# A change to a kernel

A Trainium2 kernel in raw Bass. Each change is traced through the code before it is run; then its result is given, and at the end why.

## The inputs

From the reference program:

~~~python
kernel_name = 'mk_gnn_preln_d2_gnn_r8_225e76'
~~~

The reference program's inputs, by name, type and shape:

~~~text
x: float32 [6250, 256]
src: int32 [200000]
dst: int32 [200000]
edge_attr_96: float32 [200000, 96]
L0_gnn_W_rel: float32 [256, 512]
L0_gnn_b_rel: float32 [512]
L0_gnn_W_root: float32 [256, 512]
L0_gnn_W_ih: float32 [2048, 512]
L0_gnn_W_hh: float32 [2048, 512]
L0_gnn_b_ih: float32 [2048]
L0_gnn_b_hh: float32 [2048]
L0_gnn_W_fc: float32 [512, 256]
L0_gnn_b_fc: float32 [256]
L1_gnn_u: float32 [8, 64]
L1_gnn_W1: float32 [608, 1024]
L1_gnn_b1: float32 [1024]
L1_gnn_W2: float32 [1024, 256]
L1_gnn_b2: float32 [256]
~~~

## The kernel

This version passes the check below. Parts that the changes do not touch are left out, as marked.

~~~python
import concourse.bass as bass
from concourse import mybir
from contextlib import ExitStack
N, E = 6250, 200000
D, F, H, G3, Z = 256, 96, 512, 3, 1024
P = 128
NT = -(-N // P)
NPAD = NT * P
J = 8
UNIT = P * J
NU = -(-E // UNIT)
UPI = 4
EPAD = NU * UNIT
K = 30
NR = 2
SB = 400
NB = E // SB
LNG = 7
RING = 4
BANKS = 3
HSCALE = 1024.0
# ... lines 22 to 24 left out
PAIRS = NU + NT
assert NU == UPI * NT and NT % LNG == 0 and E % SB == 0
def build(nc, x, src, dst, edge, wrel, brel, wroot, wih, bih, bhh, wfc, bfc, u0, w1, b1, w2, b2, out):
    f32, f16, i32, i16, u32 = (mybir.dt.float32, mybir.dt.float16, mybir.dt.int32, mybir.dt.int16,
                               mybir.dt.uint32)
    ALU, ACT, AX = mybir.AluOpType, mybir.ActivationFunctionType, mybir.AxisListType
    ds = bass.ds
    hsplit = nc.dram_tensor("hsplit", (NPAD, 2 * D), f16).ap()
    with ExitStack() as ctx:
# ... lines 34 to 37 left out
        def sem(name):
            return ctx.enter_context(nc.semaphore(name))
        Wrel = sb("Wrel", [P, 2, H], f32)
        Wroot = sb("Wroot", [P, 2, H], f32)
        Wih = sb("Wih", [P, 4, G3, H], f32)
        Wfc = sb("Wfc", [P, 4, D], f32)
        W1h = sb("W1h", [P, 2, Z], f32)
        W1e = sb("W1e", [F, 3, Z], f32)
        W2 = sb("W2", [P, 8, D], f32)
# ... lines 47 to 50 left out
        bfc_r = sb("bfc_r", [P, D], f32)
        b2_r = sb("b2_r", [P, D], f32)
        u_c = sb("u_c", [64, 1], f32)
        ident = sb("ident", [P, P], f32)
        node = sb("node", [P, NT], f32)
        base = sb("base", [P, NT + 1], f32)
        col = sb("col", [P, P], f32)
        dtab = sb("dtab", [P, NU * J], i16)
# ... lines 59 to 61 left out
        hasany = sb("hasany", [P, NT], f32)
        rcnt = sb("rcnt", [P, NT], f32)
        blk = sb("blk", [P, NT], f32)
        blku = sb("blku", [P, NT], u32)
        blo = sb("blo", [P, NR, NT], f32)
        bhi = sb("bhi", [P, NR, NT], f32)
        brow = sb("brow", [P, NR, NT], u32)
        bnow = sb("bnow", [P, NR], u32)
        tab = sb("tab", [1, NU + 1], i32)
        flags = sb("flags", [1, 2], i32)
        agg = sb("agg", [P, NT + 1, D], f32)
        rows = [sb(f"rows{q}", [P, J, 2 * D], f16) for q in range(2)]
        hot = sb("hot", [P, RING, J, P], f16)
        xblk = [sb(f"xblk{r}", [P, K, F], f32) for r in range(NR)]
        xneg = sb("xneg", [P, K, F], f32)
        mask = sb("mask", [P, NR, K], f32)
        neg = sb("neg", [P, NR, K], f32)
        part = sb("part", [P, 2, 2, F], f32)
        feat = sb("feat", [P, 3, F], f32)
        xa = sb("xa", [P, D], f32)
        aggs = sb("aggs", [P, D], f32)
        ahT = sb("ahT", [P, 4, P], f32)
        h1T = sb("h1T", [P, 4, P], f32)
        gio = sb("gio", [P, G3, 4, P], f32)
        hlT = sb("hlT", [P, 4, P], f32)
        xf = sb("xf", [P, D], f32)
        x2 = sb("x2", [P, D], f32)
        h2 = sb("h2", [P, D], f32)
        h2T = sb("h2T", [P, 2, P], f32)
        featT = sb("featT", [F, 3, P], f32)
        zT = sb("zT", [P, 8, P], f32)
        ob = sb("ob", [P, D], f32)
        rs = sb("rs", [P, NT], f32)
        nm = sb("nm", [P, NT], f32)
        st = sb("st", [P, LNG, 6], f32)
        mv = sb("mv", [P, LNG, 2], f32)
        lna = sb("lna", [P, LNG], f32)
        lnb = sb("lnb", [P, LNG], f32)
        lny = sb("lny", [P, LNG], f32)
        rs2 = sb("rs2", [P, 1], f32)
# ... lines 102 to 124 stand in the diff
        fl = xneg_row[0:1, 2500:2506]
        cntt = xneg_row[:, 2600:2600 + NT]
# ... lines 127 to 136 stand in the diff
        pTA = pb("pTA", [P, 4, P], f32)
        pT23 = pb("pT23", [P, 512], f32)
        pF = pb("pF", [P, 512], f32)
        pB = [pb(f"pB{q}", [P, 4, P], f32) for q in range(2)]
        pFE, pT2 = pF[:, 0:D], pT23[:, 0:D]
        l_w, l_x, l_d, l_e, l_c = sem("l_w"), [sem("l_x0"), sem("l_x1")], sem("l_d"), sem("l_e"), sem("l_c")
        consts = sem("consts")
        pd = sem("pd")
        erow_ready, ends_ready, ends_copied = sem("erow_ready"), sem("ends_ready"), sem("ends_copied")
        coarse_ready = sem("coarse_ready")
# ... lines 147 to 152 stand in the diff
        tab_ready = sem("tab_ready")
        lnchain = sem("lnchain")
        idx_in = [sem(f"idx_in{q}") for q in range(UPI)]
        rows_in = [sem("rows_in0"), sem("rows_in1")]
        hot_ready, pair_done, added = sem("hot_ready"), sem("pair_done"), sem("added")
        bidx = sem("bidx")
        blk_in = [sem("blk_in0"), sem("blk_in1")]
        blk_used = [sem("blk_used0"), sem("blk_used1")]
        mask_ready, neg_done, neg_used, feat_ready = sem("mask_ready"), sem("neg_done"), sem("neg_used"), sem("feat_ready")
        fchain = sem("fchain")
        mchain = sem("mchain")
        xa_in, xf_in, stored = sem("xa_in"), sem("xf_in"), sem("stored")
        sc_hg = sem("sc_hg")
        sc_h, te_T, sc_T, te_A, sc_A = sem("sc_h"), sem("te_T"), sem("sc_T"), sem("te_A"), sem("sc_A")
        te_B, sc_B, ve_c, sc_tc, ve_hl = sem("te_B"), sem("sc_B"), sem("ve_c"), sem("sc_tc"), sem("ve_hl")
        te_FC, ve_x2, ve_ln, sc_h2, te_T2, sc_T2 = (sem("te_FC"), sem("ve_x2"), sem("ve_ln"), sem("sc_h2"),
                                                    sem("te_T2"), sem("sc_T2"))
        te_T3, sc_T3, te_D, sc_D, te_E, ve_res, ve_out = (sem("te_T3"), sem("sc_T3"), sem("te_D"), sem("sc_D"),
                                                          sem("te_E"), sem("ve_res"), sem("ve_out"))
        lchain, rchain, schain = sem("lchain"), sem("rchain"), sem("schain")
        r_idx, r_clear, r_in, rdchain = sem("r_idx"), sem("r_clear"), sem("r_in"), sem("rdchain")
        block = ctx.enter_context(nc.Block())
        ADDED0 = 2
        DONE0 = RING
        turn = sem("turn")
        def alone(eng):
            eng.sem_inc(turn, 1)
        def first(n):
            return isinstance(n, int) and n == 0
        def tile_of(ap, t):
            return ap[:, ds(t, 1)]
        def ended(eng, u):
            return eng.value_load(tab[0:1, ds(u, 1)], min_val=0, max_val=NT)
# ... lines 186 to 190 left out
            body(NT - 1, True, True, True, True)
            body(NT, False, True, True, True)
            body(NT + 1, False, False, True, True)
            body(NT + 2, False, False, False, True)
        def run(eng, body):
            steps = schedule(body)
            next(steps)
            with eng.Fori(3, NT - 1) as i:
                body(i, True, True, True, True)
            for _ in steps:
                pass
        @block.sync
        def _(sp):
            sp.dma_start(erow_i, dst[0:E].rearrange("(b s) -> s b", s=SB)[SB - 1:SB, :],
                         allow_slow_non_contiguous=True).then_inc(l_e, 16)
            for g in range(2):
                sp.dma_start(xg[g], x[g * LNG * P:(g + 1) * LNG * P, :].rearrange("(t p) d -> p t d", p=P)).then_inc(l_x[g], 16)
            sp.dma_start(d32.rearrange("p (u j) -> p u j", j=J), dst.rearrange("(u p j) -> p u j", p=P, j=J)).then_inc(l_d, 16)
# ... lines 209 to 232 stand in the diff
                        sp.wait_ge(rows_in[q % 2], 16 * J * (2 * i + q // 2 + 1))
                        sp.dma_start(sidx[:, q, :], src[ds((i * UPI + UPI + q) * UNIT, UNIT), :]
                                     .rearrange("(p j) o -> p (j o)", j=J)).then_inc(idx_in[q], 16)
                next_sources(0)
                if E_:
                    sp.wait_ge(ve_out, i - 2)
                    sp.dma_start(out[ds((i - 3) * P, P), :], ob[:, :]).then_inc(stored, 16)
                next_sources(1)
                if T and not (isinstance(i, int) and i == NT):
                    sp.wait_ge(te_T, i)
                    sp.dma_start(xa[:, :], x[ds(i * P, P), :]).then_inc(xa_in, 16)
                next_sources(2)
                next_sources(3)
                if B and not (isinstance(i, int) and i == NT + 1):
                    sp.wait_ge(ve_x2, i - 1)
                    sp.dma_start(xf[:, :], x[ds((i - 1) * P, P), :]).then_inc(xf_in, 16)
            run(sp, body)
            redo = sp.value_load(flags[0:1, 0:1], min_val=0, max_val=1)
            sp.wait_ge(stored, 16 * NT)
            with sp.If(redo):
                with sp.Fori(0, NT) as t:
                    sp.wait_ge(te_T, t + NT)
                    sp.wait_ge(ve_out, t + NT)
                    sp.dma_start(xa[:, :], x[ds(t * P, P), :]).then_inc(xa_in, 16)
                    sp.dma_start(xf[:, :], x[ds(t * P, P), :]).then_inc(xf_in, 16)
                    sp.wait_ge(ve_out, t + NT + 1)
                    sp.dma_start(out[ds(t * P, P), :], ob[:, :]).then_inc(stored, 16)
                    sp.wait_ge(stored, (t + NT + 1) * 16)
                    alone(sp)
        @block.gpsimd
        def _(pool):
            def const(ins):
                ins.then_inc(consts, 1)
            const(nc.gpsimd.iota(node[:, :], [[P, NT]], 0, 1, allow_small_or_imprecise_dtypes=True))
            const(nc.gpsimd.iota(base[:, :], [[P, NT + 1]], 0, 0, allow_small_or_imprecise_dtypes=True))
            const(nc.gpsimd.iota(col[:, :], [[1, P]], 0, 0, allow_small_or_imprecise_dtypes=True))
            const(nc.gpsimd.memset(ident[:, :], 0.0))
# ... lines 270 to 280 stand in the diff
                if t >= SLOTS:
                    pool.wait_ge(fine_used, t - SLOTS + 1)
# ... lines 283 to 288 stand in the diff
            def gather_blocks(r, f):
                if not first(f):
                    pool.wait_ge(blk_used[r], f)
                nc.gpsimd.tensor_copy(bnow[:, r:r + 1], tile_of(brow[:, r, :], f)).then_inc(bidx, 1)
                pool.wait_ge(bidx, 2 * f + r + 1)
                alone(pool)
                pool.indirect_dma_start(xblk[r][:, :, :].rearrange("p k f -> p (k f)"), None, edge,
                                        bass.IndirectOffsetOnAxis(ap=bnow[:, r:r + 1], axis=0),
                                        bounds_check=E - K, oob_is_err=False).then_inc(blk_in[r], 16)
            def body(i, units, T, B, E_):
                if units:
                    for q in range(UPI):
                        if q == 2 and T:
                            gather_blocks(1, i - 1)
                        pool.wait_ge(idx_in[q], (i + 1) * 16)
                        if not (isinstance(i, int) and i == 0 and q < 2):
                            u2 = i * UPI + q - 2
                            pool.wait_ge(pair_done, ended(pool, u2 + 1) + (u2 + 1 + DONE0))
                            alone(pool)
                        for j in range(J):
                            pool.indirect_dma_start(rows[q % 2][:, j, :], None, hsplit,
# ... lines 310 to 317 left out
            most = pool.value_load(flags[0:1, 1:2], min_val=0, max_val=E)
            with pool.If(redo):
# ... lines 320 to 322 left out
                pool.indirect_dma_start(xblk[0][:, :, :].rearrange("p k f -> p (k f)"), None, edge,
                                        bass.IndirectOffsetOnAxis(ap=bnow[:, 0:1], axis=0),
                                        bounds_check=E - K, oob_is_err=False).then_inc(r_in, 16)
                pool.wait_ge(r_in, 16)
                alone(pool)
                with pool.Fori(0, NT):
                    with pool.Fori(0, most, K):
# ... lines 330 to 333 left out
                        pool.indirect_dma_start(xblk[0][:, :, :].rearrange("p k f -> p (k f)"), None, edge,
                                                bass.IndirectOffsetOnAxis(ap=rxu, axis=0),
                                                bounds_check=E - K, oob_is_err=False).then_inc(r_in, 16)
        @block.scalar
        def _(act):
            def copy(o, i, scale=1.0):
                return nc.scalar.activation(o, i, ACT.Copy, scale=scale)
            act.dma_start(u_c[:, :], u0).then_inc(l_c, 16)
            act.dma_start(w1u, w1[D + 3 * F:D + 3 * F + 64, :]).then_inc(l_c, 16)
            act.dma_start(brel_c[:, :], brel).then_inc(l_c, 16)
            act.dma_start(gb[:, :], bih).then_inc(l_c, 16)
            act.dma_start(gb2[:, :], bhh).then_inc(l_c, 16)
            act.dma_start(b1_c[:, :], b1).then_inc(l_c, 16)
            def write_h(g):
                act.wait_ge(ln_split, g + 1)
                act.dma_start(hsplit[g * LNG * P:(g + 1) * LNG * P, :].rearrange("(t p) d -> p t d", p=P),
                              hs[g % 2]).then_inc(h_out[g % 2], 16)
            for g in range(NT // LNG):
                act.wait_ge(ln_stats, g + 1)
                if g >= 2:
                    act.wait_ge(h_out[g % 2], 16 * (g // 2))
# ... lines 355 to 364 stand in the diff
            act.wait_ge(tab_ready, 1)
            BITES = 4
            def shift_block(n, r, q):
                if q == 0:
                    act.wait_ge(mask_ready, 2 * n + r + 1)
                    act.wait_ge(blk_in[r], 16 * (n + 1))
                    if not (first(n) and r == 0):
                        act.wait_ge(neg_used, 2 * n + r)
                step = -(-K // BITES)
                for k in range(q * step, min(K, (q + 1) * step)):
                    last = nc.scalar.activation(xneg[:, k, :], xblk[r][:, k, :], ACT.Identity,
                                                bias=neg[:, r, k:k + 1])
                if q == BITES - 1:
                    last.then_inc(neg_done, 1)
            def stage_h(n, t, sums):
                act.wait_ge(xa_in, 16 * (n + 1))
                if not first(n):
                    act.wait_ge(te_T, n)
                nc.scalar.activation(xa[:, :], xa[:, :], ACT.Relu, bias=tile_of(nm, t), scale=tile_of(rs, t))
                if sums is not None:
                    act.wait_ge(added, sums)
                copy(aggs[:, :], agg[:, ds(t, 1), :].rearrange("p o d -> p (o d)"), 1.0 / HSCALE).then_inc(sc_h, 1)
            def stage_T(n):
# ... lines 388 to 390 left out
                copy(ahT[:, :, :], pTA[:, :, :]).then_inc(sc_T, 1)
            def stage_A(n):
# ... lines 393 to 395 left out
                for m in range(4):
                    last = nc.scalar.activation(h1T[:, m, :], pTA[:, m, :], ACT.Relu, bias=brel_c[:, m:m + 1])
                last.then_inc(sc_A, 1)
            def stage_B(n, m):
# ... lines 400 to 402 left out
                for g, (row, func) in enumerate(((0, ACT.Sigmoid), (2, ACT.Tanh), (3, ACT.Sigmoid))):
                    last = nc.scalar.activation(gio[:, g, m, :], pB[m % 2][:, g, :], func,
                                                bias=gb[:, 4 * row + m:4 * row + m + 1])
                last.then_inc(sc_B, 1)
            def stage_tc(n):
                act.wait_ge(ve_c, n + 1)
                nc.scalar.activation(gio[:, 0, :, :], gio[:, 1, :, :], ACT.Tanh).then_inc(sc_tc, 1)
            def stage_T3(n):
# ... lines 411 to 413 left out
                copy(featT[:, :, :], pT23[0:F, 0:3 * P].rearrange("p (c n) -> p c n", c=3)).then_inc(sc_T3, 1)
            def stage_h2(n):
# ... lines 416 to 418 left out
                nc.scalar.activation(h2[:, :], x2[:, :], ACT.Relu, bias=nm2[:, :], scale=rs2[:, :]).then_inc(sc_h2, 1)
            def stage_T2(n):
# ... lines 421 to 423 left out
                copy(h2T[:, :, :], pT2.rearrange("p (k n) -> p k n", k=2)).then_inc(sc_T2, 1)
            def stage_D(n, g):
# ... lines 426 to 428 left out
                for m in range(4):
                    last = nc.scalar.activation(zT[:, 4 * g + m, :], pB[g][:, m, :], ACT.Relu,
                                                bias=b1_c[:, 4 * g + m:4 * g + m + 1])
                last.then_inc(sc_D, 1)
            def body(i, units, T, B, E_):
# ... lines 434 to 442 left out
                if T:
                    whole = PAIRS + 2 + ADDED0 if not units else ended(act, i * UPI + 1) + (i * UPI + 2 + ADDED0)
# ... lines 445 to 483 left out
                    stage_h2(n)
                    stage_T2(n)
                    stage_D(n, 0)
                    stage_D(n, 1)
        @block.tensor
        def _(pe):
            def mm(o, l, r, a, b):
                return nc.tensor.matmul(o, l, r, start=a, stop=b)
            pe.sem_inc(pair_done, DONE0)
            pe.wait_ge(consts, 11)
            pe.wait_ge(erow_ready, 1)
            pTf = pTA[:, :, :].rearrange("p a n -> p (a n)")
            mm(pTf[:, 0:NB], ones1, erow, True, True).then_inc(ends_ready, 1)
            pe.wait_ge(l_c, 16 * 6)
            for m in range(8):
                last = mm(pT23[:, m:m + 1], w1u[:, m * P:(m + 1) * P], u_c[:, :], True, True)
            last.then_inc(bias_mm, 1)
# ... lines 501 to 510 stand in the diff
                with pe.Fori(ended(pe, u), ended(pe, u + 1) + 1) as t:
                    p = pe.snap(t + u)
                    k = pe.snap(p & (RING - 1))
                    bank = pe.snap(p % BANKS)
                    pe.wait_ge(hot_ready, p + 1)
                    pe.wait_ge(added, p + ADDED0)
                    for j in range(J):
                        for half in range(2):
                            last = mm(acc[:, ds(bank, 1), 0:D], hot[:, ds(k, 1), j, :],
                                      rows[q][:, j, half * D:(half + 1) * D], j + half == 0, j + half == J)
                    last.then_inc(pair_done, 1)
            def stage_T(n):
                pe.wait_ge(sc_h, n + 1)
                if not first(n):
                    pe.wait_ge(sc_A, n)
                for c in range(2):
                    nc.tensor.transpose(pTA[:, c, :], aggs[:, c * P:(c + 1) * P], ident[:, :])
                for c in range(2):
                    last = nc.tensor.transpose(pTA[:, 2 + c, :], xa[:, c * P:(c + 1) * P], ident[:, :])
                last.then_inc(te_T, 1)
            def stage_A(n):
                pe.wait_ge(sc_T, n + 1)
                for m in range(4):
                    for c in range(4):
                        w = (Wrel, Wroot)[c // 2]
                        last = mm(pTA[:, m, :], w[:, c % 2, m * P:(m + 1) * P], ahT[:, c, :], c == 0, c == 3)
                last.then_inc(te_A, 1)
            def stage_B(n, ms):
                pe.wait_ge(sc_A, n + 1)
                for m in ms:
# ... lines 541 to 544 left out
                    for g in range(G3):
                        for c in range(4):
                            last = mm(pB[m % 2][:, g, :], Wih[:, c, g, m * P:(m + 1) * P], h1T[:, c, :], c == 0, c == 3)
                    last.then_inc(te_B, 1)
            def stage_FC(n):
# ... lines 550 to 552 left out
                for c in range(4):
                    last = mm(pFE, hlT[:, c, :], Wfc[:, c, :], c == 0, c == 3)
                last.then_inc(te_FC, 1)
            def stage_T3(n):
# ... lines 557 to 559 left out
                for c in range(3):
                    last = nc.tensor.transpose(pT23[0:F, c * P:(c + 1) * P], feat[:, c, :], ident[:, :])
                last.then_inc(te_T3, 1)
            def stage_T2(n):
                pe.wait_ge(sc_h2, n + 1)
                pe.wait_ge(sc_T3, n + 1)
                for c in range(2):
                    last = nc.tensor.transpose(pT2[:, c * P:(c + 1) * P], h2[:, c * P:(c + 1) * P], ident[:, :])
                last.then_inc(te_T2, 1)
            def stage_D(n):
                pe.wait_ge(sc_T3, n + 1)
                for g in range(2):
                    pe.wait_ge(sc_B, 4 * n + 3 + g)
                    for m in range(4):
                        w = slice((4 * g + m) * P, (4 * g + m + 1) * P)
                        for c in range(3):
                            mm(pB[g][:, m, :], W1e[:, c, w], featT[:, c, :], c == 0, False)
                        if g == 0 and m == 0:
                            pe.wait_ge(sc_T2, n + 1)
                        for c in range(2):
                            last = mm(pB[g][:, m, :], W1h[:, c, w], h2T[:, c, :], False, c == 1)
                    last.then_inc(te_D, 1)
            def stage_E(n):
                pe.wait_ge(sc_D, 2 * n + 2)
                pe.wait_ge(ve_x2, n + 1)
                for c in range(8):
                    last = mm(pFE, zT[:, c, :], W2[:, c, :], c == 0, c == 7)
                last.then_inc(te_E, 1)
            def body(i, units, T, B, E_):
                def pairs_of(q):
# ... lines 590 to 595 stand in the diff
                    stage_E(i - 3)
                pairs_of(1)
                if T:
                    stage_T(i - 1)
                if B:
                    stage_B(i - 2, (2, 3))
                pairs_of(2)
                if B:
                    stage_T3(i - 2)
                    stage_FC(i - 2)
                if T:
                    stage_A(i - 1)
                pairs_of(3)
                if B:
                    stage_T2(i - 2)
                    stage_D(i - 2)
            run(pe, body)
            redo = pe.value_load(flags[0:1, 0:1], min_val=0, max_val=1)
# ... lines 614 to 625 left out
        def _(dve):
            ts, tt, stt = nc.vector.tensor_scalar, nc.vector.tensor_tensor, nc.vector.scalar_tensor_tensor
            copy, reduce = nc.vector.tensor_copy, nc.vector.tensor_reduce
# ... lines 629 to 632 left out
                    ins.then_inc(sem_, 1)
                    dve.wait_ge(sem_, count)
                return link
            pro = chain(pd, 0)
            def rstd(link, y, var, v, s):
                link(ts(v, var, EPS, None, ALU.add))
                link(ts(s.bitcast(i32), v.bitcast(i32), 1, None, ALU.logical_shift_right))
                link(ts(y.bitcast(i32), s.bitcast(i32), -1.0, float(0x5F3759DF), ALU.mult, ALU.add))
                link(ts(v, v, -0.5, None, ALU.mult))
                for _ in range(3):
                    if y.shape[1] == 1:
                        link(stt(s, y, v, y, ALU.mult, ALU.mult))
                    else:
                        link(tt(s, y, y, ALU.mult))
                        link(tt(s, s, v, ALU.mult))
                    link(stt(y, s, 1.5, y, ALU.add, ALU.mult))
            dve.wait_ge(l_e, 16)
            copy(erow, erow_i).then_inc(erow_ready, 1)
# ... lines 651 to 663 stand in the diff
                    last = nc.vector.bn_stats(st[:, t, :], xg[g % 2][:, t, :])
                pro(last)
                for t in range(LNG):
# ... lines 667 to 696 stand in the diff
            for r in range(NR):
                s, far = cntt, rcnt_tmp
                pro(ts(s, start[:, 0:NT], float(K * r), None, ALU.add))
                pro(ts(browf, s, float(E - K), None, ALU.min))
                pro(tt(blo[:, r, :], s, browf, ALU.subtract))
                pro(tt(bhi[:, r, :], end[:, :], browf, ALU.subtract))
# ... lines 703 to 716 stand in the diff
            pro(reduce(fl[:, 0:1], cmpt, AX.X, ALU.max))
            pro(reduce(fl[:, 1:2], pF[0:1, 256:256 + P], AX.X, ALU.max))
# ... lines 719 to 737 stand in the diff
            dve.reg_mov(two, NT)
            def add_sums(p):
                dve.wait_ge(pair_done, p + (DONE0 - 1))
                dve.wait_ge(added, p + ADDED0)
                to = agg[:, ds(dve.snap(two), 1), :]
                tt(to, to, acc[:, ds((p + 1) % BANKS, 1), 0:D], ALU.add).then_inc(added, 1)
            def pairs(u):
                with dve.Fori(ended(dve, u), ended(dve, u + 1) + 1) as t:
                    p = dve.snap(t + u)
                    dve.wait_ge(pair_done, p + 1)
                    stt(hot[:, ds(p & (RING - 1), 1), :, :].rearrange("p o j n -> p (o j) n"),
                        dtab[:, ds(u * J, J)].unsqueeze(2).to_broadcast([P, J, P]), tile_of(base, t),
                        col[:, :].unsqueeze(1).to_broadcast([P, J, P]), ALU.subtract, ALU.is_equal
                        ).then_inc(hot_ready, 1)
                    add_sums(p)
                    dve.reg_mov(two, one)
                    dve.reg_mov(one, t)
            def block_max(n, r):
                dve.wait_ge(neg_done, 2 * n + r + 1)
                reduce(part[:, r, 1, :], xneg[:, :, :].rearrange("p k f -> p f k"), AX.X, ALU.max).then_inc(neg_used, 1)
            def block_own(n, r):
                chain(fchain, n * NR + r)(
                    tt(xblk[r][:, :, :], xblk[r][:, :, :], mask[:, r, :].unsqueeze(2).to_broadcast([P, K, F]), ALU.mult))
            def block_sum(n, r):
                reduce(part[:, r, 0, :], xblk[r][:, :, :].rearrange("p k f -> p f k"), AX.X, ALU.add).then_inc(blk_used[r], 1)
            def features(link, n, t, s, m):
                if not first(n):
                    dve.wait_ge(te_T3, n)
                link(ts(feat[:, 1, :], m, tile_of(hasany, t), None, ALU.mult))
                copy(feat[:, 0, :], s)
                ts(feat[:, 2, :], s, tile_of(rcnt, t), None, ALU.mult).then_inc(feat_ready, 1)
            def combine(n, t):
                link = chain(rchain, n * 3)
                link(tt(part[:, 0, 1, :], part[:, 0, 1, :], part[:, 1, 1, :], ALU.max))
                link(tt(part[:, 0, 0, :], part[:, 0, 0, :], part[:, 1, 0, :], ALU.add))
                features(link, n, t, part[:, 0, 0, :], part[:, 0, 1, :])
            def stage_c(n):
                dve.wait_ge(sc_B, 4 * n + 4)
                tt(gio[:, 1, :, :], gio[:, 0, :, :], gio[:, 1, :, :], ALU.mult).then_inc(ve_c, 1)
# ... lines 777 to 779 left out
                tt(hlT[:, :, :], gio[:, 0, :, :], gio[:, 2, :, :], ALU.mult).then_inc(ve_hl, 1)
            def stage_LN(n):
# ... lines 782 to 784 left out
                tt(x2[:, :], pFE, xf[:, :], ALU.add).then_inc(ve_x2, 1)
                dve.wait_ge(ve_x2, n + 1)
                link(tt(x2[:, :], x2[:, :], bfc_r[:, :], ALU.add))
                link(nc.vector.bn_stats(st[:, 0, :], x2[:, :]))
                alone(dve)
                link(nc.vector.bn_aggr(mv[:, 0, :], st[:, 0, :]))
                rstd(link, rs2[:, :], mv[:, 0, 1:2], lna[:, 0:1], lnb[:, 0:1])
                link(stt(nm2[:, :], mv[:, 0, 0:1], -1.0, rs2[:, :], ALU.mult, ALU.mult))
                dve.sem_inc(ve_ln, 1)
            def stage_res(n):
                link = chain(schain, n)
                dve.wait_ge(sc_h2, n + 1)
                link(tt(x2[:, :], x2[:, :], h2[:, :], ALU.add))
                tt(x2[:, :], x2[:, :], b2_r[:, :], ALU.add).then_inc(ve_res, 1)
            def stage_out(n):
# ... lines 800 to 803 left out
                tt(ob[:, :], pFE, x2[:, :], ALU.add).then_inc(ve_out, 1)
            def body(i, units, T, B, E_):
                whole_loop = not (isinstance(i, int) and i == NT - 1)
# ... lines 807 to 842 left out
            most = dve.value_load(flags[0:1, 1:2], min_val=0, max_val=E)
            with dve.If(redo):
# ... lines 845 to 853 left out
                row, lo, hi, far = (rx[:, q:q + 1] for q in range(4))
                nxt = rx[:, 4:5]
                with dve.Fori(0, NT) as t:
                    link(nc.vector.memset(s, 0.0))
                    link(nc.vector.memset(m, -BIG))
                    link(copy(nxt, tile_of(start, t)))
                    alone(dve)
                    with dve.Fori(0, most, K):
                        link(ts(row, nxt, float(E - K), None, ALU.min))
                        link(tt(lo, nxt, row, ALU.subtract))
                        link(tt(hi, tile_of(end, t), row, ALU.subtract))
                        link(tt(far, nxt, tile_of(end, t), ALU.is_ge))
                        link(stt(row, far, FAR, row, ALU.mult, ALU.add))
                        link(copy(rxu, row))
                        dve.sem_inc(r_idx, 1)
                        link(ts(nxt, nxt, float(K), None, ALU.add))
                        link(ts(own, col[:, 0:K], lo, None, ALU.is_ge))
                        link(stt(own, col[:, 0:K], hi, own, ALU.is_lt, ALU.mult))
                        link(ts(off, own, 1.0, BIG, ALU.subtract, ALU.mult))
# ... lines 873 to 875 left out
                        blk_ = xblk[0][:, :, :]
                        link(tt(xneg[:, :, :], blk_, own.unsqueeze(2).to_broadcast([P, K, F]), ALU.mult))
                        link(reduce(part[:, 1, 0, :], xneg[:, :, :].rearrange("p k f -> p f k"), AX.X, ALU.add))
                        link(tt(s, s, part[:, 1, 0, :], ALU.add))
                        link(tt(xneg[:, :, :], blk_, off.unsqueeze(2).to_broadcast([P, K, F]), ALU.add))
                        link(reduce(part[:, 1, 1, :], xneg[:, :, :].rearrange("p k f -> p f k"), AX.X, ALU.max))
                        link(tt(m, m, part[:, 1, 1, :], ALU.max))
# ... lines 883 to 889 left out
def kernel(**inputs):
# ... lines 891 to 900 left out
    arrays = {
# ... lines 902 to 905 left out
        "wrel": np.ascontiguousarray(a["L0_gnn_W_rel"]),
        "brel": by_partition(a["L0_gnn_b_rel"]),
        "wroot": np.ascontiguousarray(a["L0_gnn_W_root"]),
        "wih": np.ascontiguousarray(a["L0_gnn_W_ih"].T),
        "bih": by_partition(a["L0_gnn_b_ih"]),
        "bhh": by_partition(a["L0_gnn_b_hh"]),
        "wfc": np.ascontiguousarray(a["L0_gnn_W_fc"]),
        "bfc": a["L0_gnn_b_fc"].reshape(1, D),
        "u0": np.ascontiguousarray(a["L1_gnn_u"][0].reshape(-1, 1)),
        "w1": np.ascontiguousarray(a["L1_gnn_W1"]),
        "b1": by_partition(a["L1_gnn_b1"]),
        "w2": np.ascontiguousarray(a["L1_gnn_W2"]),
        "b2": a["L1_gnn_b2"].reshape(1, D),
# ... lines 919 to 922 left out
    out = nc.dram_tensor("out", (NPAD, D), mybir.dt.float32, kind="ExternalOutput").ap()
# ... lines 924 to 927 left out
~~~

## The check

Each version is built for the chip and then run in the instruction-level simulator with its race detector on. The run must end, and the outputs must be finite and agree with the reference within bounds. A version can fail by a data race, a semaphore race, a deadlock, NaN or inf, wrong values, a read of memory that it has not written, or a refusal by the build. The simulator fills memory that was never written with NaN and refuses most reads of bytes that still belong to an earlier tile. The race detector takes semaphore waits and drains, with what follows from them, as order. Queue order serves between TensorE's matmuls and transposes, except in the row-tile case below; on another engine it does not order a compute instruction's write after an earlier compute instruction's read, whatever the distance. It also counts as data races, when nothing orders them, two engines on one PSUM bank and 32-partition quadrant, reads included; two matmuls from different row tiles of one tiling mode into one bank and quadrant; and two Pool instructions in which different Q7 cores both read or both write the same 16 partitions, the cores being counted from each operand's start partition. A wait on an engine's compute instruction covers its earlier compute instructions. Most reads of SBUF or PSUM bytes last written under another tensor's name are refused, padding included.

## Change 1, to the kernel above

~~~diff
--- before.py
+++ after.py
@@ -102,23 +102,30 @@
         nm2 = sb("nm2", [P, 1], f32)
         aflat = agg[:, :, :].rearrange("p t d -> p (t d)")
         GX = LNG * D
-        xg = [aflat[:, q * GX:(q + 1) * GX].rearrange("p (t d) -> p t d", t=LNG) for q in range(2)]
-        hg = [aflat[:, (2 + q) * GX:(3 + q) * GX].rearrange("p (t d) -> p t d", t=LNG) for q in range(2)]
-        hs = [aflat[:, (4 + q) * GX:(5 + q) * GX].bitcast(f16).rearrange("p (t d) -> p t d", t=LNG)
-              for q in range(2)]
+        def group(buf, at, dt):
+            return buf[:, at:at + GX].bitcast(dt).rearrange("p (t d) -> p t d", t=LNG)
+        wihf = Wih[:, :, :, :].rearrange("p k g m -> p (k g m)")
+        rows1f = rows[1][:, :, :].rearrange("p j n -> p (j n)").bitcast(f32)
+        xg = [group(wihf, 0, f32), group(wihf, GX, f32)]
+        hg = [group(wihf, 2 * GX, f32), group(W1h[:, :, :].rearrange("p k m -> p (k m)"), 0, f32)]
+        hs = [group(W2[:, :, :].rearrange("p k m -> p (k m)"), 0, f16), group(rows1f, 0, f16)]
+        rs_s, nm_s = rcnt, hasany
         SLOTS = 7
-        fine = [xblk[0][:, :, :].rearrange("p k f -> p (k f)")[:, q * SB:(q + 1) * SB].bitcast(i32)
-                for q in range(SLOTS)]
+        x0f = xblk[0][:, :, :].rearrange("p k f -> p (k f)")
+        fine = [x0f[:, q * SB:(q + 1) * SB].bitcast(i32) for q in range(SLOTS)]
         x1f = xblk[1][:, :, :].rearrange("p k f -> p (k f)")
-        ends_b = x1f[:, 0:NB]
-        junk = x1f[:, NB:2 * NB]
-        erow = x1f[0:1, 2 * NB:3 * NB]
-        erow_i = x1f[0:1, 3 * NB:4 * NB].bitcast(i32)
+        ends_b = x1f[:, 0:NB // 2].bitcast(i16)
+        giof = gio[:, :, :, :].rearrange("p g m n -> p (g m n)")
+        zTf = zT[:, :, :].rearrange("p m n -> p (m n)")
+        junk = [giof[:, q * SB:(q + 1) * SB] for q in range(3)] + [zTf[:, q * SB:(q + 1) * SB] for q in range(2)] + [
+            w[:, :, :].rearrange("p m n -> p (m n)")[:, 0:SB] for w in (ahT, h1T)]
+        hotf = [hot[:, q, :, :].rearrange("p j n -> p (j n)").bitcast(f32) for q in range(RING)]
+        erow = hotf[2][0:1, 0:NB]
+        erow_i = hotf[3][0:1, 0:NB].bitcast(i32)
         d32 = xneg[:, :, :].rearrange("p k f -> p (k f)")[:, 0:NU * J].bitcast(i32)
         xneg_row = xneg[:, :, :].rearrange("p k f -> p (k f)")
-        cmp = aflat[0:1, 0:NU * NT].rearrange("p (u t) -> p u t", u=NU)
-        tabf = xneg_row[0:1, 2048:2048 + NU + 1]
-        lim = xneg_row[0:1, 1600:1600 + NU]
+        lim = xneg_row[:, 1600:1602]
+        tcnt = xneg_row[:, 1610:1612]
         limt = xneg_row[0:1, 1800:1800 + NT]
         cmpt = xneg_row[0:1, 1900:1900 + NT]
         mrow = xneg_row[0:1, 2300:2300 + P]
@@ -127,10 +134,9 @@
         mcnt = xneg_row[:, 2700:2701]
         browf = xneg_row[:, 2720:2720 + NT]
         rcnt_tmp = xneg_row[:, 2780:2780 + NT]
-        shA = hot[:, 0, :, :].rearrange("p j n -> p (j n)").bitcast(f32)[:, 0:P]
-        shB = hot[:, 1, :, :].rearrange("p j n -> p (j n)").bitcast(f32)[:, 0:P]
+        shA, shB = hotf[0][:, 0:P], hotf[1][:, 0:P]
+        ones1 = hotf[0][0:1, P:2 * P]
         w1u = rows[0][0:64, :, :].rearrange("p j n -> p (j n)").bitcast(f32)[:, 0:Z]
-        ones1 = rows[1][0:1, 0, 0:2 * P].bitcast(f32)
         rx = mask[:, 0, 0:8]
         rxu = mask[:, 1, 0:1].bitcast(u32)
         acc = pb("acc", [P, BANKS, 512], f32)
@@ -147,6 +153,7 @@
         fine_in = [sem(f"fine_in{q}") for q in range(SLOTS)]
         fine_used = sem("fine_used")
         start_ready, shifted, bias_mm = sem("start_ready"), sem("shifted"), sem("bias_mm")
+        zeroed, tile_ends, tcnt_ready, tcnt_T = sem("zeroed"), sem("tile_ends"), sem("tcnt_ready"), sem("tcnt_T")
         mcnt_ready, mcnt_T, pro_done = sem("mcnt_ready"), sem("mcnt_T"), sem("pro_done")
         ln_stats, ln_h, ln_split = sem("ln_stats"), sem("ln_h"), sem("ln_split")
         h_out = [sem("h_out0"), sem("h_out1")]
@@ -209,24 +216,24 @@
             for q in range(UPI):
                 sp.dma_start(sidx[:, q, :], src[q * UNIT:(q + 1) * UNIT, :].rearrange("(p j) o -> p (j o)", j=J)).then_inc(idx_in[q], 16)
             for g in range(2, NT // LNG):
-                sp.wait_ge(ln_split, g - 1)
+                sp.wait_ge(sc_hg, g - 1)
                 sp.dma_start(xg[g % 2], x[g * LNG * P:(g + 1) * LNG * P, :].rearrange("(t p) d -> p t d", p=P)).then_inc(l_x[g % 2], 16)
             sp.dma_start(xa[:, :], x[0:P, :]).then_inc(xa_in, 16)
             sp.dma_start(xf[:, :], x[0:P, :]).then_inc(xf_in, 16)
-            for dst_ap, src_ap in (
-                (Wrel[:, :, :], wrel.rearrange("(k p) m -> p k m", p=P)),
-                (Wroot[:, :, :], wroot.rearrange("(k p) m -> p k m", p=P)),
-                (Wih[:, :, 0, :], wih[:, 0:H].rearrange("(k p) m -> p k m", p=P)),
-                (Wih[:, :, 1, :], wih[:, 2 * H:3 * H].rearrange("(k p) m -> p k m", p=P)),
-                (Wih[:, :, 2, :], wih[:, 3 * H:4 * H].rearrange("(k p) m -> p k m", p=P)),
-                (Wfc[:, :, :], wfc.rearrange("(k p) m -> p k m", p=P)),
-                (W1h[:, :, :], w1[0:D, :].rearrange("(k p) m -> p k m", p=P)),
-                (W1e[:, :, :], w1[D:D + 3 * F, :].rearrange("(k p) m -> p k m", p=F)),
-                (W2[:, :, :], w2.rearrange("(k p) m -> p k m", p=P)),
-                (bfc_r[:, :], bfc.to_broadcast([P, D])),
-                (b2_r[:, :], b2.to_broadcast([P, D])),
-            ):
+            def load(dst_ap, src_ap):
                 sp.dma_start(dst_ap, src_ap).then_inc(l_w, 16)
+            sp.wait_ge(ln_split, NT // LNG)
+            load(Wrel[:, :, :], wrel.rearrange("(k p) m -> p k m", p=P))
+            load(Wroot[:, :, :], wroot.rearrange("(k p) m -> p k m", p=P))
+            load(Wfc[:, :, :], wfc.rearrange("(k p) m -> p k m", p=P))
+            load(W1e[:, :, :], w1[D:D + 3 * F, :].rearrange("(k p) m -> p k m", p=F))
+            load(bfc_r[:, :], bfc.to_broadcast([P, D]))
+            load(b2_r[:, :], b2.to_broadcast([P, D]))
+            for g, row in enumerate((0, 2, 3)):
+                load(Wih[:, :, g, :], wih[:, row * H:(row + 1) * H].rearrange("(k p) m -> p k m", p=P))
+            load(W1h[:, :, :], w1[0:D, :].rearrange("(k p) m -> p k m", p=P))
+            sp.wait_ge(h_out[0], 16 * ((NT // LNG + 1) // 2))
+            load(W2[:, :, :], w2.rearrange("(k p) m -> p k m", p=P))
             def body(i, units, T, B, E_):
                 def next_sources(q):
                     if units and not (isinstance(i, int) and i == NT - 1):
@@ -270,11 +277,14 @@
             const(nc.gpsimd.memset(shA, 0.0))
             const(nc.gpsimd.memset(shB, 0.0))
             const(nc.gpsimd.memset(ones1, 1.0))
-            const(nc.gpsimd.iota(lim, [[UNIT, NU]], UNIT, 0, allow_small_or_imprecise_dtypes=True))
+            const(nc.gpsimd.iota(lim, [[UNIT, 2]], UNIT, 2 * UNIT, allow_small_or_imprecise_dtypes=True))
             pool.wait_ge(consts, 8)
             for ap, off in ((ident[:, :], 0), (shA, -1), (shB, P - 1)):
                 const(nc.gpsimd.affine_select(out=ap, in_=ap, compare_op=ALU.not_equal, fill=1.0, base=off,
                                               pattern=[[-1, P]], channel_multiplier=1))
+            nc.gpsimd.memset(x0f[:, SLOTS * SB:K * F], 0.0)
+            nc.gpsimd.memset(x1f[:, NB // 2:K * F], 0.0).then_inc(zeroed, 1)
+            nc.gpsimd.memset(aflat, 0.0).then_inc(added, ADDED0 - 1)
             drows = dst[0:E].rearrange("(b s) -> b s", s=SB)
             for t in range(NT):
                 pool.wait_ge(coarse_ready, t + 1)
@@ -283,6 +293,11 @@
                 pool.indirect_dma_start(fine[t % SLOTS], None, drows,
                                         bass.IndirectOffsetOnAxis(ap=blku[:, t:t + 1], axis=0),
                                         bounds_check=NB - 1, oob_is_err=False).then_inc(fine_in[t % SLOTS], 16)
+                if t % LNG == LNG - 1:
+                    g = t // LNG
+                    pool.wait_ge(ln_h, g + 1)
+                    nc.gpsimd.tensor_tensor(hs[g % 2][:, :, D:2 * D], hg[g % 2], hs[g % 2][:, :, 0:D],
+                                            ALU.subtract).then_inc(ln_split, 1)
             pool.wait_ge(tab_ready, 1)
             for q in range(2):
                 pool.wait_ge(h_out[q], 16 * ((NT // LNG + 1 - q) // 2))
@@ -355,10 +370,10 @@
                 for t in range(LNG):
                     c = g * LNG + t
                     last = nc.scalar.activation(hg[g % 2][:, t, :], xg[g % 2][:, t, :], ACT.Relu,
-                                                bias=nm[:, c:c + 1], scale=rs[:, c:c + 1])
+                                                bias=nm_s[:, c:c + 1], scale=rs_s[:, c:c + 1])
                 last.then_inc(sc_hg, 1)
                 act.wait_ge(sc_hg, g + 1)
-                copy(hs[g % 2][:, :, 0:D], hg[g % 2], HSCALE).then_inc(ln_h, 1)
+                copy(hs[g % 2][:, :, 0:D], hg[g % 2]).then_inc(ln_h, 1)
                 if g >= 1:
                     write_h(g - 1)
             write_h(NT // LNG - 1)
@@ -501,10 +516,14 @@
             pe.wait_ge(start_ready, 1)
             mm(pF[:, 0:NT], shA, start[:, 0:NT], True, False)
             mm(pF[:, 0:NT], shB, start[:, 1:NT + 1], False, True).then_inc(shifted, 1)
+            mm(pB[0][:, 0, 0:NT], ones1, start[0:1, 1:NT + 1], True, True).then_inc(tile_ends, 1)
+            pe.wait_ge(tcnt_ready, 1)
+            for h in range(2):
+                last = nc.tensor.transpose(pB[1][0:1, h, :], tcnt[:, h:h + 1], ident[:, :])
+            last.then_inc(tcnt_T, 1)
             pe.wait_ge(mcnt_ready, 1)
             nc.tensor.transpose(pF[0:1, 256:256 + P], mcnt, ident[:, :]).then_inc(mcnt_T, 1)
             pe.wait_ge(tab_ready, 1)
-            pe.wait_ge(l_w, 16 * 11)
             def pairs(u, q, v):
                 pe.wait_ge(rows_in[q], 16 * J * (v + 1))
                 alone(pe)
@@ -590,6 +609,8 @@
                     if units:
                         pairs(i * UPI + q, q % 2, 2 * i + q // 2)
                 pairs_of(0)
+                if isinstance(i, int) and i == 1:
+                    pe.wait_ge(l_w, 16 * 11)
                 if B:
                     stage_B(i - 2, (0, 1))
                 if E_:
@@ -651,13 +672,16 @@
             dve.wait_ge(ends_ready, 1)
             pro(copy(ends_b, pTA[:, :, :].rearrange("p a n -> p (a n)")[:, 0:NB]))
             dve.wait_ge(consts, 11)
-            for g in range(NT // LNG):
-                for t in range(g * LNG, (g + 1) * LNG):
-                    pro(ts(junk, ends_b, node[:, t:t + 1], 0.0, ALU.is_lt, ALU.add, accum_out=blk[:, t:t + 1]))
+            def coarse(g):
                 w = slice(g * LNG, (g + 1) * LNG)
+                for q in range(LNG):
+                    t = g * LNG + q
+                    last = ts(junk[q][:, 0:NB // 2].bitcast(i16), ends_b, node[:, t:t + 1], 0.0, ALU.is_lt, ALU.add,
+                              accum_out=blk[:, t:t + 1])
+                pro(last)
                 pro(ts(blk[:, w], blk[:, w], float(NB - 1), None, ALU.min))
                 copy(blku[:, w], blk[:, w]).then_inc(coarse_ready, LNG)
-            for g in range(NT // LNG):
+            def norm(g):
                 w = slice(g * LNG, (g + 1) * LNG)
                 dve.wait_ge(l_x[g % 2], 16 * (g // 2 + 1))
                 for t in range(LNG):
@@ -667,30 +691,41 @@
                     last = nc.vector.bn_aggr(mv[:, t, :], st[:, t, :])
                 pro(last)
                 rstd(pro, rs[:, w], mv[:, :, 1], lna[:, :], lnb[:, :])
-                stt(nm[:, w], mv[:, :, 0], -1.0, rs[:, w], ALU.mult, ALU.mult).then_inc(ln_stats, 1)
+                pro(stt(nm[:, w], mv[:, :, 0], -1.0, rs[:, w], ALU.mult, ALU.mult))
+                ts(rs_s[:, w], rs[:, w], HSCALE, None, ALU.mult)
+                ts(nm_s[:, w], nm[:, w], HSCALE, None, ALU.mult).then_inc(ln_stats, 1)
+            def place(g):
                 for q in range(LNG):
                     t = g * LNG + q
                     dve.wait_ge(fine_in[t % SLOTS], 16 * (t // SLOTS + 1))
-                    ts(junk[:, 0:SB], fine[t % SLOTS], node[:, t:t + 1], 0.0, ALU.is_lt, ALU.add,
+                    ts(junk[q], fine[t % SLOTS], node[:, t:t + 1], 0.0, ALU.is_lt, ALU.add,
                        accum_out=start[:, t:t + 1]).then_inc(fine_used, 1)
-                    dve.wait_ge(fine_used, t + 1)
-                dve.wait_ge(ln_h, g + 1)
-                stt(hs[g % 2][:, :, D:2 * D], hg[g % 2], HSCALE, hs[g % 2][:, :, 0:D],
-                    ALU.mult, ALU.subtract).then_inc(ln_split, 1)
-            nc.vector.memset(start[:, NT:NT + 1], float(E))
+                dve.wait_ge(fine_used, LNG * (g + 1))
+            for g in range(NT // LNG + 1):
+                if g < NT // LNG:
+                    coarse(g)
+                    norm(g)
+                if g >= 1:
+                    place(g - 1)
+            pro(nc.vector.memset(start[:, NT:NT + 1], float(E)))
             pro(stt(start[:, 0:NT], blk[:, :], float(SB), start[:, 0:NT], ALU.mult, ALU.add))
-            start_ready_ins = copy(junk[:, 0:1], start[:, NT:NT + 1])
-            start_ready_ins.then_inc(start_ready, 1)
+            dve.sem_inc(start_ready, 1)
             dve.wait_ge(l_d, 16)
             copy(dtab[:, :], d32)
             dve.wait_ge(l_c, 16 * 6)
             tt(gb[:, :], gb[:, :], gb2[:, :], ALU.add)
             dve.wait_ge(bias_mm, 1)
             tt(b1_c[:, :], b1_c[:, :], pT23[:, 0:8], ALU.add)
+            dve.wait_ge(tile_ends, 1)
+            for h in range(2):
+                last = ts(junk[h][:, 0:NT], pB[0][:, 0, 0:NT], lim[:, h:h + 1], 0.0, ALU.is_le, ALU.add,
+                          accum_out=tcnt[:, h:h + 1])
+            last.then_inc(tcnt_ready, 1)
             dve.wait_ge(shifted, 1)
             pro(copy(end[:, :], pF[:, 0:NT]))
             pro(tt(cntt, end[:, :], start[:, 0:NT], ALU.subtract))
             reduce(mcnt, cntt, AX.X, ALU.max).then_inc(mcnt_ready, 1)
+            dve.wait_ge(ln_h, NT // LNG)
             ts(hasany[:, :], cntt, 0.0, None, ALU.is_gt)
             pro(ts(rcnt[:, :], cntt, 1.0, None, ALU.max))
             pro(nc.vector.reciprocal(rcnt[:, :], rcnt[:, :]))
@@ -703,14 +738,10 @@
                 pro(tt(far, s, end[:, :], ALU.is_ge))
                 pro(stt(browf, far, FAR, browf, ALU.mult, ALU.add))
                 pro(copy(brow[:, r, :], browf))
-            for q in range(2):
-                dve.wait_ge(h_out[q], 16 * ((NT // LNG + 1 - q) // 2))
             tile_end = start[0:1, 1:NT + 1]
-            pro(tt(cmp, tile_end.unsqueeze(1).to_broadcast([1, NU, NT]), lim.unsqueeze(2).to_broadcast([1, NU, NT]),
-                   ALU.is_le))
-            nc.vector.memset(tabf[:, 0:1], 0.0)
-            pro(reduce(tabf[:, 1:NU + 1], cmp, AX.X, ALU.add))
-            pro(copy(tab[:, :], tabf))
+            nc.vector.memset(tab[:, 0:1], 0)
+            dve.wait_ge(tcnt_T, 1)
+            pro(copy(tab[:, 1:NU + 1].rearrange("o (p h) -> o h p", h=2), pB[1][0:1, 0:2, 0:NU // 2]))
             pro(ts(limt, base[0:1, 1:NT + 1], float(UPI * UNIT // P), float(UNIT), ALU.mult, ALU.add))
             pro(tt(cmpt, tile_end, limt, ALU.is_gt))
             dve.wait_ge(mcnt_T, 1)
@@ -719,19 +750,15 @@
             pro(ts(fl[:, 2:3], fl[:, 1:2], float(NR * K), None, ALU.is_gt))
             pro(tt(fl[:, 0:1], fl[:, 0:1], fl[:, 2:3], ALU.max))
             pro(copy(flags[:, :], fl[:, 0:2]))
-            nc.vector.memset(aflat, 0.0).then_inc(added, ADDED0 - 1)
             for b in range(BANKS):
                 last = nc.vector.memset(acc[:, b, :], 0.0)
             last.then_inc(added, 1)
-            for r in range(NR):
-                nc.vector.memset(xblk[r][:, :, :], 0.0)
-            pro(nc.vector.memset(xneg[:, :, :], 0.0))
+            dve.wait_ge(zeroed, 1)
             def masks(n, r):
                 link = chain(mchain, (n * NR + r) * 2)
                 link(ts(mask[:, r, :], col[:, 0:K], tile_of(blo[:, r, :], n), None, ALU.is_ge))
                 link(stt(mask[:, r, :], col[:, 0:K], tile_of(bhi[:, r, :], n), mask[:, r, :], ALU.is_lt, ALU.mult))
                 ts(neg[:, r, :], mask[:, r, :], 1.0, BIG, ALU.subtract, ALU.mult).then_inc(mask_ready, 1)
-            pro(copy(junk[:, 0:1], xneg[:, 0, 0:1]))
             dve.sem_inc(tab_ready, 1)
             one, two = dve.alloc_register("tile_one_back"), dve.alloc_register("tile_two_back")
             dve.reg_mov(one, NT)
~~~

### Trace

1. The diff in order.
- Aliases: `xg`, `hg`, `hs` move from `agg` to `Wih`, `W1h`, `W2`, `rows[1]`; `rs_s, nm_s = rcnt, hasany`.
- `ends_b` becomes i16 in `xblk[1]`; seven `junk` areas lie in `gio`, `zT`, `ahT`, `h1T`; `erow`, `erow_i`, `ones1` lie in `hot`. `lim` and `tcnt` are [P,2] in `xneg`.
- New semaphores: `zeroed`, `tile_ends`, `tcnt_ready`, `tcnt_T`.
- SP: x reload waits `sc_hg`; weight loads wait `ln_split`, and W2 waits `h_out[0]`.
- Pool: new `lim` iota, three memsets, and the hi/lo split.
- ACT: scaled Relu, unscaled copy.
- PE: a K=1 broadcast into `pB[0]`, two transposes into `pB[1]`, `l_w` wait moved.
- DVE: coarse/norm/place interleaved; table built by count and transpose; memsets removed.

2. Sizes. GX = 7*256 = 1792 floats. `Wih` has 6144 per partition against 3*1792 = 5376; `W1h`, `W2` have 2048; `rows[1]` is 4096 f16 = 2048 floats. In f16, 1792 floats give 3584 = 7*512. `gio` 1536 ≥ 1200, `zT` 1024 ≥ 800, `ahT` and `h1T` 512 ≥ 400. A `hot` slot is 512 floats: 500 for `erow`, and `ones1` ends at 256. `ends_b` is 250 floats = 500 i16. In `xneg`, `d32` ends at 1568, and 1600:1602 and 1610:1612 are free. No new tile is allocated.

3. Does an x reload overwrite a group still in use? SP for g=2 waits `sc_hg`≥1, the Relu of group 0. That Relu waited `ln_stats`≥1, which follows `pro(last)` over `bn_stats`. Both readers of `xg[0]` are done; for g=6 the wait is 5, group 4. Closed.

4. Can ACT rewrite `hg` or `hs` under Pool or the DMA? At g=2 ACT waits `h_out[0]`≥16. That DMA was issued by `write_h(0)` after `ln_split`≥1, and Pool raises it on the subtract that reads `hg[0]` and `hs[0]`. At g=6 the wait is 48, groups 0, 2 and 4. Closed.

5. Does the loop close on itself? Take g=3. DVE runs `coarse(3)`, then `norm(3)`, which waits for x group 3, hence `sc_hg`≥2, Relu of group 1. That needs only `ln_stats`≥2. `place(2)` waits for tiles 14..20; Pool issues them after splits 0 and 1 (`ln_h`≥2) and `fine_used` from 8 to 14, given by `place(1)` in the previous trip. For g=6, ACT needs write 4, hence split 4, hence `ln_h`≥5 and `fine_used` up to 28, from `place(3)`. `norm(6)` runs before `place(5)`, and it needs only Relu 4, whose `h_out[0]`≥32 rests on split 2, hence `place(1)`. The extra trip g=7 runs `place(6)`. Every edge points to an earlier trip.

6. Scaling. Relu(1024*rs*x + 1024*nm) is 1024*h; `hs` low takes its f16, and Pool writes `hg - hs`. This is the earlier HSCALE*h − low. Pool operands are SBUF with start partition 0, so no core crosses. `rs_s` is `rcnt`: is it overwritten early? `dve.wait_ge(ln_h, NT // LNG)` stands before the writes to `hasany` and `rcnt`, and each `ln_h` follows its group's Relu. Closed.

7. Junk areas. In `coarse`, seven outputs go to seven places, and `pro(last)` covers them; `place` ends with `fine_used`≥7(g+1). So each rewrite is ordered by a wait. i16 input with an fp32 pointer scalar is legal, since the Trainium skill's DVE scalar page describes conversion of streams on load; the accumulator target `blk` stays f32. Ids below 6250 fit i16. Whether a builder check objects to an i16 main output with accumulation is not shown, and the 0/1 outputs and the f32 accumulator give it no clear ground.

8. Removed xblk and xneg memsets. Are all bytes written? `xblk[0]` 0:2800 gets seven fine slots, filled by `blk` clamped to NB−1; 2800:2880 is memset. `xblk[1]` 0:250 holds i16 pairs and the rest is memset. As floats these bytes are tiny and finite: the top half is at most 0x1869, below any NaN exponent. A skipped gather therefore multiplies finite values by a zero mask. Its mask is empty, because `far` is set when s≥end while `lo` and `hi` were taken before the FAR shift. `xneg` is written for all k 0..29 by `shift_block` before `block_max`. Pool memsets against later gathers: DVE waits `zeroed` before `tab_ready`, and Pool waits `tab_ready`.

9. `added`. Pool adds 1 after `memset(aflat)`, DVE adds 1 after the acc memsets. Can a wait be met by the wrong one? The smallest printed wait is p+2 with p=0, and the add at p=0 itself sits behind `added`≥2, so only both together meet it. Later waits see DVE's adds in order. `acc` needs no further drain, because PE also waits `added`. No ambiguity.

10. Table. lim[p,h] = 1024*(1+h+2p); for u=2p+h that is the old (u+1)*1024. `ones1` (K=1) broadcasts start[0,1:50] to 128 partitions, and the count of is_le equals the old reduce. Transposes put column h on row 0 of `pB[1]`; `"o (p h) -> o h p"` over 98 p writes tab[1+2p+h]. Last: p=97, h=1 gives 196. NU+1 = 197 matches.

11. PSUM and order there. DVE reads `pB[0]` after `tile_ends`; PE waits `tcnt_ready` before writing `pB[1]`; DVE reads it after `tcnt_T`. The `mcnt` transpose writes `pF` after `mcnt_ready`, which follows the `end` copy. Banks never meet at once. `start_ready` is a bare `sem_inc`, but `pro(stt(...))` waited first, with `start[:, NT]` also under `pro`.

12. `hot` reuse. `erow_i` is read before `erow_ready`, `erow` before `ends_ready`, `ones1` before `tile_ends`, `shA`/`shB` before `shifted`. DVE waits on the last three, and PE's wait on `erow_ready` carries the first, all before its first `hot` write. Constants: eight, then three, makes 11 as waited.

13. Weights. `ln_split`≥7 means all xg, hg reads are over, so `Wih` and `W1h` may load. W2 covers `hs[0]`, and the wait is 16*4=64, groups 0, 2, 4, 6. `hs[1]` is released for gathers by Pool's wait of 48. Loads: 6+3+1+1 = 11. PE waits 16*11 at i=1 before `stage_T(0)` and `stage_A(0)`, the first printed weight use. `schedule`'s opening trips are left out, but T at trip 1 handles n=0. `bfc_r` is read by DVE in `stage_LN`, whose opening waits are left out; the data comes from `pFE` of `stage_FC`, behind PE's wait.

14. Junk tensors under later writers: ACT writes `ahT`, `gio`, `zT` after `tab_ready`, and DVE's junk writes precede it through `tcnt_ready` and later `pro` waits.

15. Forecast: no fault is found. The riskiest new access is weight loading over `hg` and `hs` scratch, closed by `sp.wait_ge(ln_split, NT // LNG)` and the `h_out[0]` wait of 64. Remaining doubt lies in the i16 accumulating compare and the left-out `schedule` lines.

Verdict before the run: it passes the check (chance of passing: 83 in 100).

### Result

The version passed the check.

## Why change 1 passed

A near version was refused by the build:

~~~text
ValueError: I-302: Engine Pool is invalid for TensorScalarPtr instruction. Must be DVE. A scalar_tensor_tensor runs only on the Vector engine (DVE), and the compiler refuses the program. Use nc.vector.scalar_tensor_tensor
  line 948, in kernel: build(nc, *args, out)
  line 268, in build: @block.gpsimd
  line 298, in _: nc.gpsimd.scalar_tensor_tensor(hs[g % 2][:, :, D:2 * D], hg[g % 2], HSCALE, hs[g % 2][:, :, 0:D],
~~~

From that version to this one (the hunks that bear on the fault; 5 others are left out):

~~~diff
--- before.py
+++ after.py
@@ -110,4 +110,5 @@
         hg = [group(wihf, 2 * GX, f32), group(W1h[:, :, :].rearrange("p k m -> p (k m)"), 0, f32)]
         hs = [group(W2[:, :, :].rearrange("p k m -> p (k m)"), 0, f16), group(rows1f, 0, f16)]
+        rs_s, nm_s = rcnt, hasany
         SLOTS = 7
         x0f = xblk[0][:, :, :].rearrange("p k f -> p (k f)")
@@ -296,6 +297,6 @@
                     g = t // LNG
                     pool.wait_ge(ln_h, g + 1)
-                    nc.gpsimd.scalar_tensor_tensor(hs[g % 2][:, :, D:2 * D], hg[g % 2], HSCALE, hs[g % 2][:, :, 0:D],
-                                                   ALU.mult, ALU.subtract).then_inc(ln_split, 1)
+                    nc.gpsimd.tensor_tensor(hs[g % 2][:, :, D:2 * D], hg[g % 2], hs[g % 2][:, :, 0:D],
+                                            ALU.subtract).then_inc(ln_split, 1)
             pool.wait_ge(tab_ready, 1)
             for q in range(2):
@@ -370,8 +371,8 @@
                     c = g * LNG + t
                     last = nc.scalar.activation(hg[g % 2][:, t, :], xg[g % 2][:, t, :], ACT.Relu,
-                                                bias=nm[:, c:c + 1], scale=rs[:, c:c + 1])
+                                                bias=nm_s[:, c:c + 1], scale=rs_s[:, c:c + 1])
                 last.then_inc(sc_hg, 1)
                 act.wait_ge(sc_hg, g + 1)
-                copy(hs[g % 2][:, :, 0:D], hg[g % 2], HSCALE).then_inc(ln_h, 1)
+                copy(hs[g % 2][:, :, 0:D], hg[g % 2]).then_inc(ln_h, 1)
                 if g >= 1:
                     write_h(g - 1)
@@ -691,8 +692,8 @@
                 pro(last)
                 rstd(pro, rs[:, w], mv[:, :, 1], lna[:, :], lnb[:, :])
-                stt(nm[:, w], mv[:, :, 0], -1.0, rs[:, w], ALU.mult, ALU.mult).then_inc(ln_stats, 1)
+                pro(stt(nm[:, w], mv[:, :, 0], -1.0, rs[:, w], ALU.mult, ALU.mult))
+                ts(rs_s[:, w], rs[:, w], HSCALE, None, ALU.mult)
+                ts(nm_s[:, w], nm[:, w], HSCALE, None, ALU.mult).then_inc(ln_stats, 1)
             def place(g):
-                if g >= 1:
-                    dve.wait_ge(fine_used, LNG * g)
                 for q in range(LNG):
                     t = g * LNG + q
@@ -724,4 +726,5 @@
             pro(tt(cntt, end[:, :], start[:, 0:NT], ALU.subtract))
             reduce(mcnt, cntt, AX.X, ALU.max).then_inc(mcnt_ready, 1)
+            dve.wait_ge(ln_h, NT // LNG)
             ts(hasany[:, :], cntt, 0.0, None, ALU.is_gt)
             pro(ts(rcnt[:, :], cntt, 1.0, None, ALU.max))
~~~

The place most likely to break was the move of the hi/lo split from DVE to Pool. The near version issued `nc.gpsimd.scalar_tensor_tensor(hs[g % 2][:, :, D:2 * D], hg[g % 2], HSCALE, ...)`, and the build refused that line: "A scalar_tensor_tensor runs only on the Vector engine (DVE)". The deciding rule comes from that message.

The passing version issues `nc.gpsimd.tensor_tensor(..., ALU.subtract)`. The GPSIMD skill page describes this operation on that engine, and all its operands are in SBUF.

A plain subtract cannot apply HSCALE, so the factor moves forward. DVE writes `rs_s` and `nm_s` as `rs` and `nm` times 1024. Because 1024 is positive, the Relu yields 1024*h in `hg`; the copy rounds it to f16 without a scale, and Pool forms `hg - hs`, the same remainder as before.

`rs_s, nm_s = rcnt, hasany` borrows two buffers that are later rewritten. `dve.wait_ge(ln_h, NT // LNG)` holds those writes until all 7 groups' Relus are done. The near run stopped at the refused instruction, so it shows nothing about the later lines. A form without the `ln_h` wait was not run.

On a chip. No chip run of this version is shown, and a pass in the simulator leaves that open.

The trace in hindsight. The forecast was right. Step 6 decided it: it followed the scale through Relu, copy and subtract, and closed the reuse of `rcnt` with the `ln_h` wait. It checked Pool's memory and partitions but never asked whether the opcode exists on Pool, the point on which the near version failed.

Step 7 left open whether a builder check objects to the i16 output with accumulation; the pass settles that for this build and simulator. Step 13 rested on the left-out `schedule` lines and the left-out opening waits of `stage_LN`, and step 8 on left-out body lines; the pass shows no fault there.

To carry over. When elementwise work moves from DVE to Pool, check that the exact opcode is allowed there as well as the operand memories. If a fused scale is dropped to fit, follow the factor through each producer and check the last reader of any buffer borrowed to hold it.
